# A change to a kernel

A Trainium2 kernel in raw Bass. Each change is traced through the code before it is run; then its result is given, and at the end why.

## The inputs

From the reference program:

~~~python
kernel_name = 'mk_xattn_ffn_d1_seqx_r4_75c39f'
~~~

The reference program's inputs, by name, type and shape:

~~~text
x: float32 [8, 256, 512]
ctx_2048: float32 [8, 256, 512]
L0_xattn_theta_w: float32 [128, 256]
L0_xattn_theta_b: float32 [128]
L0_xattn_phi_w: float32 [128, 256]
L0_xattn_phi_b: float32 [128]
L0_xattn_g_w: float32 [128, 256]
L0_xattn_g_b: float32 [128]
L0_xattn_ln_gamma: float32 [128, 512]
L0_xattn_ln_beta: float32 [128, 512]
L0_xattn_out_w: float32 [256, 128]
L0_xattn_out_b: float32 [256]
L0_ffn_gate_w: float32 [32, 512]
L0_ffn_w_gate: float32 [32, 512, 192]
L0_ffn_w_up: float32 [32, 512, 192]
L0_ffn_w_down: float32 [32, 192, 512]
~~~

## The kernel

This version passes the check below. Parts that the changes do not touch are left out, as marked.

~~~python
from contextlib import ExitStack
import concourse.bass as bass
from concourse import mybir
F32 = mybir.dt.float32
ALU = mybir.AluOpType
ACT = mybir.ActivationFunctionType
AX_X = mybir.AxisListType.X
P = 128
EPS = 1e-5
TOPK = 8
LOWEST = -3.0e38
F32R = mybir.dt.float32r
BF16 = mybir.dt.bfloat16
I32 = mybir.dt.int32
def build(nc, x, ctx2, theta_w, theta_b, phi_w, phi_b, g_w, g_b, gamma, beta, out_w, out_b,
          gate_w, w_gate, w_up, w_down, out):
    NB, D, T = x.shape
    L = theta_w.shape[0]
    E, H, I = w_gate.shape
    U = D // P
    NG = NB * U
    TC = T // P
    HC = H // P
    I2 = I - P
    assert L == P and H == T
    TOK = NB * D
    REGION = TOK + P
    NT = TOK * TOPK // P + E
    SPARE = E * REGION
    WCOLS = HC * 2 * I + 2 * H
    GU_END, DA_END = HC * 2 * I, HC * 2 * I + H
# ... lines 32 to 34 left out
    with ExitStack() as es:
        def sb(name, shape, dt=F32):
            return es.enter_context(nc.sbuf_tensor(name, shape, dt))
        def sem(name):
            return es.enter_context(nc.semaphore(name))
        bank = [es.enter_context(nc.psum_tensor(f"bank{i}", [P, 512], F32)) for i in range(8)]
        THETA, PHI, GPROJ, ATT = 4, 5, 6, 7
# ... lines 42 to 73 left out
        xg = prob[:, 0:2, :]
        y_sb = prob[:, 2:4, :]
# ... lines 76 to 98 left out
        ones_b = sb("ones_b", [P, P], BF16)
        rowbase_i = sb("rowbase_i", [P, E], I32)
        rowbase = sb("rowbase", [P, E])
        lane_i = sb("lane_i", [P, 1], I32)
        lane = sb("lane", [P, 1])
        tile_no_i = sb("tile_no_i", [E, NT], I32)
        tile_no = sb("tile_no", [E, NT])
        neg_half = sb("neg_half", [P, U])
# ... lines 107 to 120 left out
        wsum = sb("wsum", [P, U])
        wrec = sb("wrec", [P, U])
        zero_rows = sb("zero_rows", [P, H])
        pad_slot = sb("pad_slot", [P, E], I32)
        pad_now = [sb(f"pad_now{i}", [P, 1], I32) for i in range(2)]
        n_col = sb("n_col", [E, 1])
        n_cmp = sb("n_cmp", [E, TOK // P])
        n_tile0 = sb("n_tile0", [E, 1])
        n_tile = sb("n_tile", [E, 1], BF16)
        cum_col = sb("cum_col", [E, 1])
        cum_row = sb("cum_row", [1, E], I32)
# ... lines 132 to 136 left out
        x_row = sb("x_row", [1, NT], I32)
        expert_of = sb("expert_of", [1, NT], I32)
        half_of = sb("half_of", [1, NT], I32)
        w_raw = sb("w_raw", [P, 2, WCOLS])
        w_hi = sb("w_hi", [P, 2, WCOLS], F32R)
        w_lo = sb("w_lo", [P, 2, WCOLS], F32R)
# ... lines 143 to 147 left out
        x_sorted = nc.dram_tensor("x_sorted", [SPARE + P, H], F32, kind="Internal").ap()
        y_sorted = nc.dram_tensor("y_sorted", [NT * P, H], F32, kind="Internal").ap()
# ... lines 150 to 159 left out
        var1_ready varh_ready var2_ready consts_i consts_f
        count_done n_col_ready n_cmp_ready n_tile0_ready n_tile_ready cum_done cum_ready past_ready owner_done
        owner_ready row_f_ready tables_ready
        pad_copied pad_zeroed hi_split expert_ready gu_done xT_done xT_hi_ready xT_lo_ready sil_ready act_ready
        actT_done aT_hi_ready aT_lo_ready aB_hi_ready y_done y_evac
        dve_passed pool_passed sp_passed combined out_stored before_done delta_ready y_key_ready y_key8_ready y_slots_ready""".split()
        S = {n: sem(n) for n in names}
        raw_loaded = [sem("raw_loaded0"), sem("raw_loaded1")]
        xg_loaded = [sem("xg_loaded0"), sem("xg_loaded1")]
        y_stored = [sem("y_stored0"), sem("y_stored1")]
        y_got_loaded = [sem("y_got_loaded0"), sem("y_got_loaded1")]
        block = es.enter_context(nc.Block())
        def wait(eng, name, value):
            if type(value) is not int or value > 0:
                eng.wait_ge(S[name], value)
        def wait_apart(eng, passed, *waits):
            for on, value in waits:
                if type(value) is not int or value > 0:
                    eng.wait_ge(on, value)
                    eng.sem_inc(S[passed], 1)
        def run_steps(eng, step):
            step(-1, False, False, True)
            step(0, False, True, True)
            step(1, True, True, True)
            with eng.Fori(2, NB - 1) as b:
                step(b, True, True, True)
            step(NB - 1, True, True, False)
            step(NB, True, False, False)
        def run_tiles(eng, step):
            step(0, 0, False, True, False)
            step(1, 1, True, True, False)
            step(2, 0, True, True, False)
            with eng.Fori(1, NT // 2 - 1) as pair:
                step(2 * pair + 1, 1, True, True, True)
                step(2 * pair + 2, 0, True, True, True)
            step(NT - 1, 1, True, False, True)
            step(NT, 0, True, False, True)
        def half(j, odd):
            return j // 2 if type(j) is int else (j - odd) // 2
        @block.sync
        def _(sp):
            def load_batch(b):
                sp.dma_start(x_all[:, bass.ds(U * b, U), :], x_v[:, bass.ds(U * b, U), :]).then_inc(S["batch_loaded"], 16)
                sp.dma_start(ctx_all[:, bass.ds(U * b, U), :], ctx_v[:, bass.ds(U * b, U), :]).then_inc(S["batch_loaded"], 16)
            load_batch(0)
            with sp.Fori(1, NB) as b:
                sp.wait_ge(S["batch_loaded"], 32 * b)
                load_batch(b)
            sp.wait_ge(S["tables_ready"], 2)
            sp.wait_ge(S["scattered"], 16 * U * TOPK * NB)
            sp.wait_ge(S["spare_zeroed"], 16)
            def load_tile(j, s, first):
                e = sp.value_load(expert_of[0:1, bass.ds(j, 1)], min_val=0, max_val=E - 1)
                row = sp.value_load(x_row[0:1, bass.ds(j, 1)], min_val=0, max_val=SPARE)
                wait_apart(sp, "sp_passed", (S["expert_ready"], e + 1), (S["xT_done"], 0 if first else j - 1))
                sp.dma_start(xg[:, s, :], x_sorted[bass.ds(row, P), :]).then_inc(xg_loaded[s], 16)
            def store_tile(j, s):
                wait_apart(sp, "sp_passed", (S["y_evac"], j + 1))
                sp.dma_start(y_sorted[bass.ds(P * j, P), :], y_sb[:, s, :]).then_inc(y_stored[s], 16)
            load_tile(0, 0, True)
            load_tile(1, 1, True)
            with sp.Fori(1, NT // 2) as pair:
                for s in range(2):
                    load_tile(2 * pair + s, s, False)
                    store_tile(2 * pair + s - 2, s)
            for s in range(2):
                store_tile(NT - 2 + s, s)
            for g in range(NG):
                sp.wait_ge(S["combined"], TOPK * (g + 1))
                sp.dma_start(out_v[:, g, :], x_all[:, g, :]).then_inc(S["out_stored"], 16)
            sp.wait_ge(S["out_stored"], 16 * NG)
        @block.gpsimd
        def _(pool):
            pool.memset(ident[:], 0.0).then_inc(S["const_zero"], 1)
            pool.memset(mean_mat[:], 1.0 / P).then_inc(S["const_ready"], 1)
            pool.memset(eps[:], EPS).then_inc(S["const_ready"], 1)
            pool.wait_ge(S["const_zero"], 1)
            pool.affine_select(out=ident[:], in_=ident[:], compare_op=ALU.not_equal, fill=1.0, base=0,
                               pattern=[[-1, P]], channel_multiplier=1).then_inc(S["const_ready"], 1)
            pool.memset(ones_b[:], 1.0).then_inc(S["const_ready"], 1)
            pool.memset(neg_half[:], -0.5).then_inc(S["const_ready"], 1)
            pool.memset(mask_sum[:], 0.0).then_inc(S["const_ready"], 1)
            pool.memset(zero_rows[:], 0.0).then_inc(S["const_ready"], 1)
            pool.iota(rowbase_i[:], [[REGION, E]], base=0, channel_multiplier=0).then_inc(S["consts_i"], 1)
            pool.iota(lane_i[:], [[0, 1]], base=0, channel_multiplier=1).then_inc(S["consts_i"], 1)
            pool.iota(tile_no_i[:], [[1, NT]], base=0, channel_multiplier=0).then_inc(S["consts_i"], 1)
            pool.wait_ge(S["const_ready"], 7)
            pool.wait_ge(S["consts_i"], 3)
            pool.affine_select(out=tri[:], in_=ones_b[:], compare_op=ALU.is_gt, fill=0.0, base=0,
                               pattern=[[1, P]], channel_multiplier=-1).then_inc(S["consts_f"], 1)
            pool.affine_select(out=tri_incl[:], in_=ones_b[0:E, 0:E], compare_op=ALU.is_ge, fill=0.0, base=0,
                               pattern=[[1, E]], channel_multiplier=-1).then_inc(S["consts_f"], 1)
            pool.tensor_copy(rowbase[:], rowbase_i[:]).then_inc(S["consts_f"], 1)
            pool.tensor_copy(lane[:], lane_i[:]).then_inc(S["consts_f"], 1)
            pool.tensor_copy(tile_no[:], tile_no_i[:]).then_inc(S["consts_f"], 1)
            pool.dma_start(x_sorted[SPARE:SPARE + P, :], zero_rows[:]).then_inc(S["spare_zeroed"], 16)
            def load_raw(e, s):
                gate_up = w_raw[:, s, 0:GU_END].rearrange("p (c i) -> p c i", c=HC)
                pool.dma_start(gate_up[:, :, 0:I], w_gate[bass.ds(e, 1), :, :].rearrange("a (c p) i -> p (a c) i", p=P)).then_inc(raw_loaded[s], 16)
                pool.dma_start(gate_up[:, :, I:2 * I], w_up[bass.ds(e, 1), :, :].rearrange("a (c p) i -> p (a c) i", p=P)).then_inc(raw_loaded[s], 16)
                pool.dma_start(w_raw[:, s, GU_END:DA_END], w_down[bass.ds(e, 1), 0:P, :].rearrange("a p h -> (a p) h")).then_inc(raw_loaded[s], 16)
                for at in (0, I2):
                    pool.dma_start(w_raw[at:at + I2, s, DA_END:WCOLS], w_down[bass.ds(e, 1), P:I, :].rearrange("a p h -> (a p) h")).then_inc(raw_loaded[s], 16)
            load_raw(0, 0)
            load_raw(1, 1)
            def pow_rstd(var, out_, ready, n, done):
                pool.wait_ge(S[ready], n)
                pool.tensor_tensor(out_, var, neg_half[:, 0:var.shape[1]], ALU.pow).then_inc(S[done], 1)
            def add_ctx(b):
                pool.wait_ge(S["xn1_ready"], b + 1)
                pool.wait_ge(S["batch_loaded"], 32 * b + 32)
                xs = x_all[:, bass.ds(U * b, U), :]
                pool.tensor_tensor(xs, xs, ctx_all[:, bass.ds(U * b, U), :], ALU.add).then_inc(S["xc_ready"], 1)
            def scatter(b, u):
                wait_apart(pool, "pool_passed", (S["slots_ready"], b + 1))
                for k in range(TOPK):
                    pool.indirect_dma_start(out=x_sorted, out_offset=bass.IndirectOffsetOnAxis(ap=slots[:, u, k:k + 1], axis=0),
                                            in_=xn2[:, u, :], in_offset=None).then_inc(S["scattered"], 16)
            def step(b, prev, cur, nxt, old=True):
                if nxt:
                    pow_rstd(var1[:], rstd1[:], "var1_ready", b + 2, "rstd1_ready")
                if prev and old:
                    scatter(b - 2, 0)
                if prev:
                    pow_rstd(varh[:], rstdh[:], "varh_ready", b, "rstdh_ready")
                if prev and old:
                    scatter(b - 2, 1)
                if cur:
                    add_ctx(b)
                if prev:
                    pow_rstd(var2[:], rstd2[:], "var2_ready", b, "rstd2_ready")
            step(-1, False, False, True)
            step(0, False, True, True)
            step(1, True, True, True, old=False)
            with pool.Fori(2, NB - 1) as b:
                step(b, True, True, True)
            step(NB - 1, True, True, False)
            step(NB, True, False, False)
            for u in range(U):
                scatter(NB - 1, u)
            def zero_padding(e, s):
                wait_apart(pool, "pool_passed", (S["pad_zeroed"], 16 * e - 16))
                pool.tensor_copy(pad_now[s][:], pad_slot[:, bass.ds(e, 1)]).then_inc(S["pad_copied"], 1)
                wait_apart(pool, "pool_passed", (S["pad_copied"], e + 1))
                pool.indirect_dma_start(out=x_sorted, out_offset=bass.IndirectOffsetOnAxis(ap=pad_now[s][:], axis=0),
                                        in_=zero_rows[:], in_offset=None).then_inc(S["pad_zeroed"], 16)
            def split(e, s, pair, reuse, more):
                free = pool.value_load(cum_row[0:1, bass.ds(e - 2, 1)], min_val=1, max_val=NT) if reuse else 0
                wait_apart(pool, "pool_passed", (raw_loaded[s], 80 * pair + 80), (S["y_done"], free))
                pool.tensor_copy(w_hi[:, s, :], w_raw[:, s, :]).then_inc(S["hi_split"], 1)
                pool.wait_ge(S["hi_split"], e + 1)
                pool.wait_ge(S["pad_zeroed"], 16 * e + 16)
                pool.tensor_tensor(w_lo[:, s, :], w_raw[:, s, :], w_hi[:, s, :].bitcast(F32), ALU.subtract).then_inc(S["expert_ready"], 1)
                if more:
                    pool.wait_ge(S["expert_ready"], e + 1)
                    load_raw(e + 2, s)
            pool.wait_ge(S["tables_ready"], 2)
            for s in range(2):
                zero_padding(s, s)
                split(s, s, 0, False, True)
            with pool.Fori(1, E // 2 - 1) as pair:
                for s in range(2):
                    zero_padding(2 * pair + s, s)
                    split(2 * pair + s, s, pair, True, True)
            for s in range(2):
                zero_padding(E - 2 + s, s)
                split(E - 2 + s, s, E // 2 - 1, True, False)
            pool.wait_ge(y_stored[0], 16 * (NT // 2))
            pool.wait_ge(y_stored[1], 16 * (NT // 2))
            pool.wait_ge(S["y_slots_ready"], 1)
            for g in range(NG):
                if g >= 2:
                    pool.wait_ge(S["combined"], TOPK * (g - 1))
                for k in range(TOPK):
                    pool.indirect_dma_start(out=y_got[:, g % 2, k, :], out_offset=None, in_=y_sorted,
                                            in_offset=bass.IndirectOffsetOnAxis(ap=slots_all[:, g, k:k + 1], axis=0)).then_inc(y_got_loaded[g % 2], 16)
        @block.scalar
        def _(act_e):
# ... lines 338 to 343 left out
            act_e.dma_start(ph_b[:], phi_b.rearrange("(l a) -> l a", a=1)).then_inc(S["vec_loaded"], 16)
            act_e.dma_start(gb_row[:], g_b.rearrange("(a l) -> a l", a=1).to_broadcast([P, L])).then_inc(S["vec_loaded"], 16)
            with nc.allow_non_contiguous_dma(reason="256 biases, once"):
                act_e.dma_start(o_b[:], out_b.rearrange("(u p) -> p u", p=P)).then_inc(S["vec_loaded"], 16)
# ... lines 348 to 351 left out
            def step(b, prev, cur, nxt):
                if cur:
                    if prev:
                        act_e.wait_ge(S["pt_done"], TC * b)
                    for t in range(TC):
                        act_e.wait_ge(S["rowmax_ready"], TC * b + t + 1)
                        act_e.activation(prob[:, t, :], bank[t][:], ACT.Exp, bias=nmax[:, t:t + 1],
                                         accum_out=esum[:, t:t + 1]).then_inc(S["exp_ready"], 1)
                if prev:
                    act_e.wait_ge(S["hB_ready"], b)
                    wait(act_e, "outp_done", U * b - U)
                    act_e.activation(hR[:], hB[:], ACT.Relu).then_inc(S["h_ready"], 1)
                if nxt:
                    if cur:
                        act_e.wait_ge(S["scores_done"], TC * b + TC)
                    act_e.wait_ge(S["theta_done"], b + 2)
                    act_e.activation(thX[:], bank[THETA][:], ACT.Identity, bias=th_b[:]).then_inc(S["theta_ready"], 1)
                    act_e.wait_ge(S["phi_done"], b + 2)
                    act_e.activation(phX[:], bank[PHI][:], ACT.Identity, bias=ph_b[:]).then_inc(S["phi_ready"], 1)
                if cur:
                    if prev:
                        act_e.wait_ge(S["pv_done"], b)
                    for s in (0, 2):
                        act_e.wait_ge(S["pt_done"], TC * b + s + 1)
                        act_e.activation(probT[:, s, :], bank[s % 2][:], ACT.Copy).then_inc(S["pt_act"], 1)
                if prev:
                    for u in range(U):
                        act_e.wait_ge(S["xnT_done"], U * b - U + u + 1)
                        wait(act_e, "logits_done", U * b - U)
                        act_e.activation(xnTb[:, u, :, :], bank[2 + u][:].rearrange("p (c t) -> p c t", c=HC), ACT.Copy).then_inc(S["xnT_ready"], 1)
                    act_e.wait_ge(S["zl_ready"], b)
                    wait(act_e, "hit_w_ready", b - 1)
                    act_e.activation(ez[:], zl[:], ACT.Exp).then_inc(S["ez_ready"], 1)
            run_steps(act_e, step)
            def xT_hi_part(j, s, first):
                act_e.wait_ge(S["xT_done"], j + 1)
                if not first:
                    act_e.wait_ge(S["gu_done"], j - 1)
                act_e.activation(xT_hi[:, s, :], bank[s][:], ACT.Copy).then_inc(S["xT_hi_ready"], 1)
            def ffn(j, s, prev, nxt, old):
                o = 1 - s
                if prev:
                    act_e.wait_ge(S["actT_done"], j)
                    if old:
                        act_e.wait_ge(S["y_done"], j - 2)
                    act_e.activation(aA_hi[:, o, :], bank[4 + o][:, 0:P], ACT.Copy).then_inc(S["aT_hi_ready"], 1)
                    act_e.activation(aB[0:I2, o, :], bank[4 + o][0:I2, P:2 * P], ACT.Copy).then_inc(S["aB_hi_ready"], 1)
                if not (type(j) is int and j == NT):
                    act_e.wait_ge(S["gu_done"], j + 1)
                    if old:
                        act_e.wait_ge(S["act_ready"], j - 1)
                    act_e.activation(sil[:, s, :], bank[2 + s][:, 0:I], ACT.Silu).then_inc(S["sil_ready"], 1)
                if nxt:
                    xT_hi_part(j + 1, o, not prev)
                if prev:
                    act_e.wait_ge(S["y_done"], j)
                    if old:
                        act_e.wait_ge(y_stored[o], 16 * half(j - 1, o))
                    act_e.activation(y_sb[:, o, :], bank[6 + o][:], ACT.Copy).then_inc(S["y_evac"], 1)
            xT_hi_part(0, 0, True)
            run_tiles(act_e, ffn)
        @block.vector
        def _(dve):
            for k in range(3):
                dve.wait_ge(S["wT_done"], k + 1)
                dve.tensor_copy(projT[:, k, :, :], bank[k][:, 0:U * L].rearrange("p (u l) -> p u l", u=U)).then_inc(S["wT_ready"], 1)
            dve.wait_ge(S["wT_done"], 5)
            dve.tensor_copy(outT[:], bank[3][:, 0:D]).then_inc(S["wT_ready"], 1)
            dve.tensor_copy(gateT[:], bank[4][:, 0:HC * E].rearrange("p (c e) -> p c e", c=HC)).then_inc(S["wT_ready"], 1)
            dve.wait_ge(S["vec_loaded"], 16 * 6)
            dve.wait_ge(S["consts_f"], 5)
            def step(b, prev, cur, nxt):
                if nxt:
                    wait_apart(dve, "dve_passed", (S["batch_loaded"], 32 * b + 64))
                    for u in range(U):
                        dve.bn_stats(bn1[:, u, :], x_all[:, bass.ds(U * b + U + u, 1), :].rearrange("p a t -> p (a t)")).then_inc(S["bn1_done"], 1)
                    wait_apart(dve, "dve_passed", (S["bn1_done"], U * b + 2 * U))
                    for u in range(U):
                        m = dve.bn_aggr(mv1[:, u, :], bn1[:, u, :])
                    m.then_inc(S["mv1_ready"], 1)
                    dve.wait_ge(S["mv1_ready"], b + 2)
                    dve.tensor_scalar(var1[:], mv1[:, :, 1], EPS, None, ALU.add).then_inc(S["var1_ready"], 1)
                if cur:
                    for t in range(TC):
# ... lines 436 to 484 left out
                if prev:
# ... lines 486 to 530 left out
                    dve.tensor_tensor(wk_all[:, bass.ds(U * b - U, U), :], wk[:],
                                      wrec[:].rearrange("p (u a) -> p u a", a=1).to_broadcast([P, U, TOPK]), ALU.mult).then_inc(S["w_ready"], 1)
                if cur:
                    dve.wait_ge(S["pv_done"], b + 1)
                    dve.bn_stats(bnO[:], bank[ATT][:]).then_inc(S["bnO_done"], 1)
                    wait_apart(dve, "dve_passed", (S["bnO_done"], b + 1))
                    dve.bn_aggr(mvO[:], bnO[:]).then_inc(S["bnO_ready"], 1)
                if nxt:
                    dve.wait_ge(S["g_done"], b + 2)
                    dve.tensor_tensor(gX[:], bank[GPROJ][:].rearrange("p (s l) -> p s l", s=TC),
                                      gb_row[:].rearrange("p (a l) -> p a l", a=1).to_broadcast([P, TC, L]), ALU.add).then_inc(S["gx_ready"], 1)
                if cur:
                    dve.wait_ge(S["mm1_done"], b + 1)
                    dve.wait_ge(S["bnO_ready"], b + 1)
                    dve.tensor_copy(mu[:], bank[PHI][:, 0:1]).then_inc(S["mu_ready"], 1)
                    dve.wait_ge(S["mu_ready"], b + 1)
                    dve.tensor_tensor(dmu[:], mvO[:, 0:1], mu[:], ALU.subtract).then_inc(S["dmu_ready"], 1)
                    dve.wait_ge(S["dmu_ready"], b + 1)
                    dve.scalar_tensor_tensor(vO[:], dmu[:], dmu[:], mvO[:, 1:2], ALU.mult, ALU.add).then_inc(S["v_ready"], 1)
            run_steps(dve, step)
            dve.wait_ge(S["w_ready"], NB)
            dve.wait_ge(S["count_done"], 2)
            dve.scalar_tensor_tensor(pad_slot[:], bank[0][:, 0:E], lane[:], rowbase[:], ALU.add, ALU.add).then_inc(S["tables_ready"], 1)
            dve.tensor_copy(n_col[:], bank[1][0:E, 0:1]).then_inc(S["n_col_ready"], 1)
            dve.wait_ge(S["n_col_ready"], 1)
            dve.tensor_scalar(n_cmp[:], tile_no[:, 0:TOK // P], float(P), n_col[:], ALU.mult, ALU.is_lt).then_inc(S["n_cmp_ready"], 1)
            dve.wait_ge(S["n_cmp_ready"], 1)
            dve.tensor_reduce(n_tile0[:], n_cmp[:], AX_X, ALU.add).then_inc(S["n_tile0_ready"], 1)
            dve.wait_ge(S["n_tile0_ready"], 1)
            dve.tensor_scalar(n_tile[:], n_tile0[:], 1.0, None, ALU.max).then_inc(S["n_tile_ready"], 1)
            dve.tensor_scalar(n_tile_b[:], ones_b[0:E, :], n_tile0[:], 1.0, ALU.mult, ALU.max).then_inc(S["n_tile_ready"], 1)
            dve.wait_ge(S["cum_done"], 1)
            dve.tensor_copy(cum_col[:], bank[2][0:E, 0:1]).then_inc(S["cum_ready"], 1)
            dve.tensor_copy(cum_row[:], bank[3][0:1, 0:E]).then_inc(S["cum_ready"], 1)
            dve.wait_ge(S["cum_ready"], 2)
            dve.tensor_scalar(past[:], tile_no[:], cum_col[:], None, ALU.is_ge).then_inc(S["past_ready"], 1)
            dve.wait_ge(S["owner_done"], 1)
            dve.tensor_copy(owner[:], bank[4][0:1, 0:NT]).then_inc(S["owner_ready"], 1)
            dve.tensor_scalar(owner_row[:], bank[4][0:1, 0:NT], float(REGION), None, ALU.mult).then_inc(S["owner_ready"], 1)
            dve.tensor_tensor(tile_in[:], tile_no[0:1, :], bank[5][0:1, 0:NT], ALU.subtract).then_inc(S["owner_ready"], 1)
            dve.wait_ge(S["owner_ready"], 3)
            dve.tensor_scalar(expert_of[:], owner[:], float(E - 1), None, ALU.min).then_inc(S["owner_ready"], 1)
            dve.scalar_tensor_tensor(row_f[:], tile_in[:], float(P), owner_row[:], ALU.mult, ALU.add).then_inc(S["row_f_ready"], 1)
            dve.wait_ge(S["owner_ready"], 4)
            dve.tensor_scalar(half_of[:], expert_of[:], 1, None, ALU.bitwise_and)
            dve.wait_ge(S["row_f_ready"], 1)
            dve.tensor_scalar(x_row[:], row_f[:], float(SPARE), None, ALU.min).then_inc(S["tables_ready"], 1)
            def xT_lo_part(j, s, first):
                dve.wait_ge(S["xT_hi_ready"], j + 1)
                if not first:
                    dve.wait_ge(S["gu_done"], j - 1)
                dve.tensor_tensor(xT_lo[:, s, :], bank[s][:], xT_hi[:, s, :].bitcast(F32), ALU.subtract).then_inc(S["xT_lo_ready"], 1)
            def ffn(j, s, prev, nxt, old):
                o = 1 - s
                if prev:
                    dve.wait_ge(S["aT_hi_ready"], j)
                    if old:
                        dve.wait_ge(S["y_done"], j - 2)
                    dve.wait_ge(S["aB_hi_ready"], j)
                    dve.tensor_tensor(aA_lo[:, o, :], bank[4 + o][:, 0:P], aA_hi[:, o, :].bitcast(F32), ALU.subtract)
                    dve.tensor_tensor(aB[I2:2 * I2, o, :], bank[4 + o][0:I2, P:2 * P], aB[0:I2, o, :].bitcast(F32), ALU.subtract).then_inc(S["aT_lo_ready"], 1)
                if not (type(j) is int and j == NT):
                    dve.wait_ge(S["sil_ready"], j + 1)
                    if old:
                        dve.wait_ge(S["actT_done"], j - 1)
                    dve.tensor_tensor(act[:, s, :], sil[:, s, :], bank[2 + s][:, I:2 * I], ALU.mult).then_inc(S["act_ready"], 1)
                if nxt:
                    xT_lo_part(j + 1, o, not prev)
            dve.wait_ge(S["before_done"], 1)
            dve.scalar_tensor_tensor(delta[:], bank[6][:, 0:E], float(P), rowbase[:], ALU.mult, ALU.subtract).then_inc(S["delta_ready"], 1)
            dve.wait_ge(S["delta_ready"], 1)
            dve.tensor_tensor(key_all[:], key_all[:], delta[:].rearrange("p (a e) -> p a e", a=1).to_broadcast([P, NG, E]), ALU.add).then_inc(S["y_key_ready"], 1)
            dve.wait_ge(S["y_key_ready"], 1)
            for g in range(NG):
                m = dve.max(y_key8[:, g, :], key_all[:, g, :])
            m.then_inc(S["y_key8_ready"], 1)
            dve.wait_ge(S["y_key8_ready"], 1)
            dve.tensor_scalar(slots_all[:], y_key8[:], -1.0, None, ALU.add).then_inc(S["y_slots_ready"], 1)
            xT_lo_part(0, 0, True)
            run_tiles(dve, ffn)
            for g in range(NG):
                dve.wait_ge(y_got_loaded[g % 2], 16 * TOPK * (g // 2 + 1))
                for k in range(TOPK):
                    if k:
                        dve.wait_ge(S["combined"], TOPK * g + k)
                    dve.scalar_tensor_tensor(x_all[:, g, :], y_got[:, g % 2, k, :], wk_all[:, g, k:k + 1], x_all[:, g, :],
                                             ALU.mult, ALU.add).then_inc(S["combined"], 1)
        @block.tensor
        def _(pe):
            pe.wait_ge(S["const_ready"], 7)
            pe.wait_ge(S["consts_f"], 5)
            pe.wait_ge(S["proj_loaded"], 48)
            for k in range(3):
                for u in range(U):
# ... lines 625 to 634 left out
            pe.wait_ge(S["wT_ready"], 5)
            def step(b, prev, cur, nxt):
                if cur:
                    pe.wait_ge(S["theta_ready"], b + 1)
# ... lines 639 to 680 left out
                    def pv(s):
                        pe.wait_ge(S["pt_act" if s % 2 == 0 else "pt_dve"], 2 * b + s // 2 + 1)
                        return pe.matmul(bank[ATT][:], gX[:, s, :], probT[:, s, :], start=(s == 0), stop=(s == TC - 1))
# ... lines 684 to 723 left out
            pe.wait_ge(S["past_ready"], 1)
            pe.wait_ge(S["key0_ready"], NB)
            pe.matmul(bank[4][0:1, 0:NT], ones_b[0:E, 0:1], past[:], start=True, stop=True)
            pe.matmul(bank[5][0:1, 0:NT], n_tile[:], past[:], start=True, stop=True).then_inc(S["owner_done"], 1)
            pe.matmul(bank[6][:, 0:E], n_tile_b[:], tri[0:E, 0:E], start=True, stop=True).then_inc(S["before_done"], 1)
            pe.wait_ge(S["tables_ready"], 2)
            def transpose_x(j, s, pair, first):
                pe.wait_ge(xg_loaded[s], 16 * pair + 16)
                if not first:
                    pe.wait_ge(S["xT_lo_ready"], j - 1)
                for c in range(HC):
                    m = pe.transpose(bank[s][:, c * P:(c + 1) * P], xg[:, s, c * P:(c + 1) * P], ident[:])
                m.then_inc(S["xT_done"], 1)
            def ffn(j, s, prev, nxt, old):
                o = 1 - s
                if prev:
                    pe.wait_ge(S["act_ready"], j)
                    if old:
                        pe.wait_ge(S["aT_lo_ready"], j - 2)
                    pe.transpose(bank[4 + o][:, 0:P], act[:, o, 0:P], ident[:])
                    pe.transpose(bank[4 + o][0:I2, P:2 * P], act[:, o, P:I], ident[:]).then_inc(S["actT_done"], 1)
                if not (type(j) is int and j == NT):
                    e = pe.value_load(expert_of[0:1, bass.ds(j, 1)], min_val=0, max_val=E - 1)
                    h = pe.value_load(half_of[0:1, bass.ds(j, 1)], min_val=0, max_val=1)
                    pe.wait_ge(S["expert_ready"], e + 1)
                    pe.wait_ge(S["xT_hi_ready"], j + 1)
                    if old:
                        pe.wait_ge(S["act_ready"], j - 1)
                    out_gu = bank[2 + s][:, 0:2 * I]
                    def gate_up(w, c):
                        return w[:, bass.ds(h, 1), c * 2 * I:(c + 1) * 2 * I].rearrange("p a i -> p (a i)")
                    for c in range(HC):
                        pe.matmul(out_gu, xT_hi[:, s, c * P:(c + 1) * P], gate_up(w_hi, c), start=(c == 0), stop=False)
                        pe.matmul(out_gu, xT_hi[:, s, c * P:(c + 1) * P], gate_up(w_lo, c), start=False, stop=False)
                    pe.wait_ge(S["xT_lo_ready"], j + 1)
                    for c in range(HC):
                        m = pe.matmul(out_gu, xT_lo[:, s, c * P:(c + 1) * P], gate_up(w_hi, c), start=False, stop=(c == HC - 1))
                    m.then_inc(S["gu_done"], 1)
                if nxt:
                    transpose_x(j + 1, o, half(j + 1, o), not prev)
                if prev:
                    h = pe.value_load(half_of[0:1, bass.ds(j - 1, 1)], min_val=0, max_val=1)
                    pe.wait_ge(S["aT_hi_ready"], j)
                    pe.wait_ge(S["aT_lo_ready"], j)
                    if old:
                        pe.wait_ge(S["y_evac"], j - 2)
                    def down(w, rows, lo, hi):
                        return w[0:rows, bass.ds(h, 1), lo:hi].rearrange("p a i -> p (a i)")
                    out_y = bank[6 + o][:]
                    pe.matmul(out_y, aA_hi[:, o, :], down(w_hi, P, GU_END, DA_END), start=True, stop=False)
                    pe.matmul(out_y, aA_hi[:, o, :], down(w_lo, P, GU_END, DA_END), start=False, stop=False)
                    pe.matmul(out_y, aB[0:I2, o, :], down(w_lo, I2, DA_END, WCOLS), start=False, stop=False)
                    pe.matmul(out_y, aA_lo[:, o, :], down(w_hi, P, GU_END, DA_END), start=False, stop=False)
                    pe.matmul(out_y, aB[:, o, :], down(w_hi, P, DA_END, WCOLS), start=False, stop=True).then_inc(S["y_done"], 1)
            transpose_x(0, 0, 0, True)
            run_tiles(pe, ffn)
_INS = ['x', 'ctx_2048', 'L0_xattn_theta_w', 'L0_xattn_theta_b', 'L0_xattn_phi_w', 'L0_xattn_phi_b', 'L0_xattn_g_w', 'L0_xattn_g_b',
        'L0_xattn_ln_gamma', 'L0_xattn_ln_beta', 'L0_xattn_out_w', 'L0_xattn_out_b', 'L0_ffn_gate_w', 'L0_ffn_w_gate', 'L0_ffn_w_up',
        'L0_ffn_w_down']
_OUTS = [((8, 256, 512), 'float32')]
def kernel(**inputs):
# ... lines 785 to 790 left out
    for name in _INS:
        a = _np.ascontiguousarray(inputs[name])
        arrays[f"in_{name}_dram"] = a
        args.append(nc.dram_tensor(f"in_{name}_dram", a.shape, _mybir.dt.from_np(a.dtype), kind="ExternalInput").ap())
    for i, (shape, dtype) in enumerate(_OUTS):
        dt = _mybir.dt.from_np(_np.dtype(dtype))
        args.append(nc.dram_tensor(f"out_{i}_dram", shape, dt, kind="ExternalOutput").ap())
# ... lines 798 to 802 left out
~~~

## The check

Each version is built for the chip and then run in the instruction-level simulator with its race detector on. The run must end, and the outputs must be finite and agree with the reference within bounds. A version can fail by a data race, a semaphore race, a deadlock, NaN or inf, wrong values, a read of memory that it has not written, or a refusal by the build. The simulator fills memory that was never written with NaN and refuses most reads of bytes that still belong to an earlier tile. The race detector takes semaphore waits and drains, with what follows from them, as order. Queue order serves between TensorE's matmuls and transposes, except in the row-tile case below; on another engine it does not order a compute instruction's write after an earlier compute instruction's read, whatever the distance. It also counts as data races, when nothing orders them, two engines on one PSUM bank and 32-partition quadrant, reads included; two matmuls from different row tiles of one tiling mode into one bank and quadrant; and two Pool instructions in which different Q7 cores both read or both write the same 16 partitions, the cores being counted from each operand's start partition. A wait on an engine's compute instruction covers its earlier compute instructions. Most reads of SBUF or PSUM bytes last written under another tensor's name are refused, padding included.

## Change 1, to the kernel above

~~~diff
--- before.py
+++ after.py
@@ -99,8 +99,6 @@
         ones_b = sb("ones_b", [P, P], BF16)
         rowbase_i = sb("rowbase_i", [P, E], I32)
         rowbase = sb("rowbase", [P, E])
-        lane_i = sb("lane_i", [P, 1], I32)
-        lane = sb("lane", [P, 1])
         tile_no_i = sb("tile_no_i", [E, NT], I32)
         tile_no = sb("tile_no", [E, NT])
         neg_half = sb("neg_half", [P, U])
@@ -121,8 +119,7 @@
         wsum = sb("wsum", [P, U])
         wrec = sb("wrec", [P, U])
         zero_rows = sb("zero_rows", [P, H])
-        pad_slot = sb("pad_slot", [P, E], I32)
-        pad_now = [sb(f"pad_now{i}", [P, 1], I32) for i in range(2)]
+        pad_row = sb("pad_row", [1, E], I32)
         n_col = sb("n_col", [E, 1])
         n_cmp = sb("n_cmp", [E, TOK // P])
         n_tile0 = sb("n_tile0", [E, 1])
@@ -160,9 +157,9 @@
         var1_ready varh_ready var2_ready consts_i consts_f
         count_done n_col_ready n_cmp_ready n_tile0_ready n_tile_ready cum_done cum_ready past_ready owner_done
         owner_ready row_f_ready tables_ready
-        pad_copied pad_zeroed hi_split expert_ready gu_done xT_done xT_hi_ready xT_lo_ready sil_ready act_ready
+        pad_first pad_zeroed hi_split expert_ready gu_done xT_done xT_hi_ready xT_lo_ready sil_ready act_ready
         actT_done aT_hi_ready aT_lo_ready aB_hi_ready y_done y_evac
-        dve_passed pool_passed sp_passed combined out_stored before_done delta_ready y_key_ready y_key8_ready y_slots_ready""".split()
+        dve_passed pool_passed act_passed combined out_stored before_done delta_ready y_key_ready y_key8_ready y_slots_ready""".split()
         S = {n: sem(n) for n in names}
         raw_loaded = [sem("raw_loaded0"), sem("raw_loaded1")]
         xg_loaded = [sem("xg_loaded0"), sem("xg_loaded1")]
@@ -189,9 +186,11 @@
             step(0, 0, False, True, False)
             step(1, 1, True, True, False)
             step(2, 0, True, True, False)
-            with eng.Fori(1, NT // 2 - 1) as pair:
+            with eng.Fori(1, NT // 2 - 2) as pair:
                 step(2 * pair + 1, 1, True, True, True)
                 step(2 * pair + 2, 0, True, True, True)
+            step(NT - 3, 1, True, True, True)
+            step(NT - 2, 0, True, True, True)
             step(NT - 1, 1, True, False, True)
             step(NT, 0, True, False, True)
         def half(j, odd):
@@ -201,29 +200,33 @@
             def load_batch(b):
                 sp.dma_start(x_all[:, bass.ds(U * b, U), :], x_v[:, bass.ds(U * b, U), :]).then_inc(S["batch_loaded"], 16)
                 sp.dma_start(ctx_all[:, bass.ds(U * b, U), :], ctx_v[:, bass.ds(U * b, U), :]).then_inc(S["batch_loaded"], 16)
+            def load_raw(e, s):
+                gate_up = w_raw[:, s, 0:GU_END].rearrange("p (c i) -> p c i", c=HC)
+                sp.dma_start(gate_up[:, :, 0:I], w_gate[bass.ds(e, 1), :, :].rearrange("a (c p) i -> p (a c) i", p=P)).then_inc(raw_loaded[s], 16)
+                sp.dma_start(gate_up[:, :, I:2 * I], w_up[bass.ds(e, 1), :, :].rearrange("a (c p) i -> p (a c) i", p=P)).then_inc(raw_loaded[s], 16)
+                sp.dma_start(w_raw[:, s, GU_END:DA_END], w_down[bass.ds(e, 1), 0:P, :].rearrange("a p h -> (a p) h")).then_inc(raw_loaded[s], 16)
+                for at in (0, I2):
+                    sp.dma_start(w_raw[at:at + I2, s, DA_END:WCOLS], w_down[bass.ds(e, 1), P:I, :].rearrange("a p h -> (a p) h")).then_inc(raw_loaded[s], 16)
             load_batch(0)
-            with sp.Fori(1, NB) as b:
+            sp.wait_ge(S["batch_loaded"], 32)
+            load_batch(1)
+            load_raw(0, 0)
+            load_raw(1, 1)
+            with sp.Fori(2, NB) as b:
                 sp.wait_ge(S["batch_loaded"], 32 * b)
                 load_batch(b)
+            for e in (2, 3):
+                sp.wait_ge(S["expert_ready"], e - 1)
+                load_raw(e, e % 2)
+            sp.wait_ge(S["const_ready"], 7)
             sp.wait_ge(S["tables_ready"], 2)
-            sp.wait_ge(S["scattered"], 16 * U * TOPK * NB)
-            sp.wait_ge(S["spare_zeroed"], 16)
-            def load_tile(j, s, first):
-                e = sp.value_load(expert_of[0:1, bass.ds(j, 1)], min_val=0, max_val=E - 1)
-                row = sp.value_load(x_row[0:1, bass.ds(j, 1)], min_val=0, max_val=SPARE)
-                wait_apart(sp, "sp_passed", (S["expert_ready"], e + 1), (S["xT_done"], 0 if first else j - 1))
-                sp.dma_start(xg[:, s, :], x_sorted[bass.ds(row, P), :]).then_inc(xg_loaded[s], 16)
-            def store_tile(j, s):
-                wait_apart(sp, "sp_passed", (S["y_evac"], j + 1))
-                sp.dma_start(y_sorted[bass.ds(P * j, P), :], y_sb[:, s, :]).then_inc(y_stored[s], 16)
-            load_tile(0, 0, True)
-            load_tile(1, 1, True)
-            with sp.Fori(1, NT // 2) as pair:
+            for e in range(E):
+                row = sp.value_load(pad_row[0:1, e:e + 1], min_val=0, max_val=SPARE - P)
+                sp.dma_start(x_sorted[bass.ds(row, P), :], zero_rows[:]).then_inc(S["pad_first" if e < 2 else "pad_zeroed"], 16)
+            with sp.Fori(2, E // 2) as pair:
                 for s in range(2):
-                    load_tile(2 * pair + s, s, False)
-                    store_tile(2 * pair + s - 2, s)
-            for s in range(2):
-                store_tile(NT - 2 + s, s)
+                    sp.wait_ge(S["expert_ready"], 2 * pair + s - 1)
+                    load_raw(2 * pair + s, s)
             for g in range(NG):
                 sp.wait_ge(S["combined"], TOPK * (g + 1))
                 sp.dma_start(out_v[:, g, :], x_all[:, g, :]).then_inc(S["out_stored"], 16)
@@ -241,27 +244,16 @@
             pool.memset(mask_sum[:], 0.0).then_inc(S["const_ready"], 1)
             pool.memset(zero_rows[:], 0.0).then_inc(S["const_ready"], 1)
             pool.iota(rowbase_i[:], [[REGION, E]], base=0, channel_multiplier=0).then_inc(S["consts_i"], 1)
-            pool.iota(lane_i[:], [[0, 1]], base=0, channel_multiplier=1).then_inc(S["consts_i"], 1)
             pool.iota(tile_no_i[:], [[1, NT]], base=0, channel_multiplier=0).then_inc(S["consts_i"], 1)
             pool.wait_ge(S["const_ready"], 7)
-            pool.wait_ge(S["consts_i"], 3)
+            pool.wait_ge(S["consts_i"], 2)
             pool.affine_select(out=tri[:], in_=ones_b[:], compare_op=ALU.is_gt, fill=0.0, base=0,
                                pattern=[[1, P]], channel_multiplier=-1).then_inc(S["consts_f"], 1)
             pool.affine_select(out=tri_incl[:], in_=ones_b[0:E, 0:E], compare_op=ALU.is_ge, fill=0.0, base=0,
                                pattern=[[1, E]], channel_multiplier=-1).then_inc(S["consts_f"], 1)
             pool.tensor_copy(rowbase[:], rowbase_i[:]).then_inc(S["consts_f"], 1)
-            pool.tensor_copy(lane[:], lane_i[:]).then_inc(S["consts_f"], 1)
             pool.tensor_copy(tile_no[:], tile_no_i[:]).then_inc(S["consts_f"], 1)
             pool.dma_start(x_sorted[SPARE:SPARE + P, :], zero_rows[:]).then_inc(S["spare_zeroed"], 16)
-            def load_raw(e, s):
-                gate_up = w_raw[:, s, 0:GU_END].rearrange("p (c i) -> p c i", c=HC)
-                pool.dma_start(gate_up[:, :, 0:I], w_gate[bass.ds(e, 1), :, :].rearrange("a (c p) i -> p (a c) i", p=P)).then_inc(raw_loaded[s], 16)
-                pool.dma_start(gate_up[:, :, I:2 * I], w_up[bass.ds(e, 1), :, :].rearrange("a (c p) i -> p (a c) i", p=P)).then_inc(raw_loaded[s], 16)
-                pool.dma_start(w_raw[:, s, GU_END:DA_END], w_down[bass.ds(e, 1), 0:P, :].rearrange("a p h -> (a p) h")).then_inc(raw_loaded[s], 16)
-                for at in (0, I2):
-                    pool.dma_start(w_raw[at:at + I2, s, DA_END:WCOLS], w_down[bass.ds(e, 1), P:I, :].rearrange("a p h -> (a p) h")).then_inc(raw_loaded[s], 16)
-            load_raw(0, 0)
-            load_raw(1, 1)
             def pow_rstd(var, out_, ready, n, done):
                 pool.wait_ge(S[ready], n)
                 pool.tensor_tensor(out_, var, neg_half[:, 0:var.shape[1]], ALU.pow).then_inc(S[done], 1)
@@ -288,42 +280,29 @@
                     add_ctx(b)
                 if prev:
                     pow_rstd(var2[:], rstd2[:], "var2_ready", b, "rstd2_ready")
+            def split(e, s, pair, reuse):
+                free = pool.value_load(cum_row[0:1, bass.ds(e - 2, 1)], min_val=1, max_val=NT) if reuse else 0
+                wait_apart(pool, "pool_passed", (raw_loaded[s], 80 * pair + 80), (S["y_done"], free))
+                hi = w_hi[:, s, :].rearrange("p (a h) -> p a h", h=H)
+                pool.tensor_tensor(hi, w_raw[:, s, :].rearrange("p (a h) -> p a h", h=H),
+                                   zero_rows[:].rearrange("p (a h) -> p a h", a=1).to_broadcast([P, WCOLS // H, H]), ALU.add).then_inc(S["hi_split"], 1)
+                pool.wait_ge(S["hi_split"], e + 1)
+                pool.tensor_tensor(w_lo[:, s, :], w_raw[:, s, :], w_hi[:, s, :].bitcast(F32), ALU.subtract).then_inc(S["expert_ready"], 1)
             step(-1, False, False, True)
             step(0, False, True, True)
+            split(0, 0, 0, False)
             step(1, True, True, True, old=False)
+            split(1, 1, 0, False)
             with pool.Fori(2, NB - 1) as b:
                 step(b, True, True, True)
             step(NB - 1, True, True, False)
             step(NB, True, False, False)
             for u in range(U):
                 scatter(NB - 1, u)
-            def zero_padding(e, s):
-                wait_apart(pool, "pool_passed", (S["pad_zeroed"], 16 * e - 16))
-                pool.tensor_copy(pad_now[s][:], pad_slot[:, bass.ds(e, 1)]).then_inc(S["pad_copied"], 1)
-                wait_apart(pool, "pool_passed", (S["pad_copied"], e + 1))
-                pool.indirect_dma_start(out=x_sorted, out_offset=bass.IndirectOffsetOnAxis(ap=pad_now[s][:], axis=0),
-                                        in_=zero_rows[:], in_offset=None).then_inc(S["pad_zeroed"], 16)
-            def split(e, s, pair, reuse, more):
-                free = pool.value_load(cum_row[0:1, bass.ds(e - 2, 1)], min_val=1, max_val=NT) if reuse else 0
-                wait_apart(pool, "pool_passed", (raw_loaded[s], 80 * pair + 80), (S["y_done"], free))
-                pool.tensor_copy(w_hi[:, s, :], w_raw[:, s, :]).then_inc(S["hi_split"], 1)
-                pool.wait_ge(S["hi_split"], e + 1)
-                pool.wait_ge(S["pad_zeroed"], 16 * e + 16)
-                pool.tensor_tensor(w_lo[:, s, :], w_raw[:, s, :], w_hi[:, s, :].bitcast(F32), ALU.subtract).then_inc(S["expert_ready"], 1)
-                if more:
-                    pool.wait_ge(S["expert_ready"], e + 1)
-                    load_raw(e + 2, s)
             pool.wait_ge(S["tables_ready"], 2)
-            for s in range(2):
-                zero_padding(s, s)
-                split(s, s, 0, False, True)
-            with pool.Fori(1, E // 2 - 1) as pair:
+            with pool.Fori(1, E // 2) as pair:
                 for s in range(2):
-                    zero_padding(2 * pair + s, s)
-                    split(2 * pair + s, s, pair, True, True)
-            for s in range(2):
-                zero_padding(E - 2 + s, s)
-                split(E - 2 + s, s, E // 2 - 1, True, False)
+                    split(2 * pair + s, s, pair, True)
             pool.wait_ge(y_stored[0], 16 * (NT // 2))
             pool.wait_ge(y_stored[1], 16 * (NT // 2))
             pool.wait_ge(S["y_slots_ready"], 1)
@@ -383,13 +362,25 @@
                     wait(act_e, "hit_w_ready", b - 1)
                     act_e.activation(ez[:], zl[:], ACT.Exp).then_inc(S["ez_ready"], 1)
             run_steps(act_e, step)
+            act_e.wait_ge(S["tables_ready"], 2)
+            act_e.wait_ge(S["scattered"], 16 * U * TOPK * NB)
+            act_e.wait_ge(S["spare_zeroed"], 16)
+            act_e.wait_ge(S["pad_first"], 16 * 2)
+            def load_tile(j, s):
+                row = act_e.value_load(x_row[0:1, bass.ds(j, 1)], min_val=0, max_val=SPARE)
+                act_e.dma_start(xg[:, s, :], x_sorted[bass.ds(row, P), :]).then_inc(xg_loaded[s], 16)
             def xT_hi_part(j, s, first):
                 act_e.wait_ge(S["xT_done"], j + 1)
                 if not first:
                     act_e.wait_ge(S["gu_done"], j - 1)
                 act_e.activation(xT_hi[:, s, :], bank[s][:], ACT.Copy).then_inc(S["xT_hi_ready"], 1)
+            def store_tile(j, s):
+                wait_apart(act_e, "act_passed", (S["y_evac"], j + 1))
+                act_e.dma_start(y_sorted[bass.ds(P * j, P), :], y_sb[:, s, :]).then_inc(y_stored[s], 16)
             def ffn(j, s, prev, nxt, old):
                 o = 1 - s
+                if not (type(j) is int and j < 2):
+                    store_tile(j - 2, s)
                 if prev:
                     act_e.wait_ge(S["actT_done"], j)
                     if old:
@@ -403,13 +394,20 @@
                     act_e.activation(sil[:, s, :], bank[2 + s][:, 0:I], ACT.Silu).then_inc(S["sil_ready"], 1)
                 if nxt:
                     xT_hi_part(j + 1, o, not prev)
+                    if not (type(j) is int and j + 3 >= NT):
+                        load_tile(j + 3, o)
                 if prev:
                     act_e.wait_ge(S["y_done"], j)
                     if old:
                         act_e.wait_ge(y_stored[o], 16 * half(j - 1, o))
                     act_e.activation(y_sb[:, o, :], bank[6 + o][:], ACT.Copy).then_inc(S["y_evac"], 1)
+            load_tile(0, 0)
+            load_tile(1, 1)
+            act_e.wait_ge(S["pad_zeroed"], 16 * (E - 2))
             xT_hi_part(0, 0, True)
+            load_tile(2, 0)
             run_tiles(act_e, ffn)
+            store_tile(NT - 1, 1)
         @block.vector
         def _(dve):
             for k in range(3):
@@ -419,7 +417,7 @@
             dve.tensor_copy(outT[:], bank[3][:, 0:D]).then_inc(S["wT_ready"], 1)
             dve.tensor_copy(gateT[:], bank[4][:, 0:HC * E].rearrange("p (c e) -> p c e", c=HC)).then_inc(S["wT_ready"], 1)
             dve.wait_ge(S["vec_loaded"], 16 * 6)
-            dve.wait_ge(S["consts_f"], 5)
+            dve.wait_ge(S["consts_f"], 4)
             def step(b, prev, cur, nxt):
                 if nxt:
                     wait_apart(dve, "dve_passed", (S["batch_loaded"], 32 * b + 64))
@@ -550,7 +548,7 @@
             run_steps(dve, step)
             dve.wait_ge(S["w_ready"], NB)
             dve.wait_ge(S["count_done"], 2)
-            dve.scalar_tensor_tensor(pad_slot[:], bank[0][:, 0:E], lane[:], rowbase[:], ALU.add, ALU.add).then_inc(S["tables_ready"], 1)
+            dve.tensor_tensor(pad_row[:], bank[0][0:1, 0:E], rowbase[0:1, :], ALU.add).then_inc(S["tables_ready"], 1)
             dve.tensor_copy(n_col[:], bank[1][0:E, 0:1]).then_inc(S["n_col_ready"], 1)
             dve.wait_ge(S["n_col_ready"], 1)
             dve.tensor_scalar(n_cmp[:], tile_no[:, 0:TOK // P], float(P), n_col[:], ALU.mult, ALU.is_lt).then_inc(S["n_cmp_ready"], 1)
@@ -618,7 +616,7 @@
         @block.tensor
         def _(pe):
             pe.wait_ge(S["const_ready"], 7)
-            pe.wait_ge(S["consts_f"], 5)
+            pe.wait_ge(S["consts_f"], 4)
             pe.wait_ge(S["proj_loaded"], 48)
             for k in range(3):
                 for u in range(U):
@@ -736,15 +734,17 @@
                 m.then_inc(S["xT_done"], 1)
             def ffn(j, s, prev, nxt, old):
                 o = 1 - s
-                if prev:
+                if not (type(j) is int and j == NT):
+                    e = pe.value_load(expert_of[0:1, bass.ds(j, 1)], min_val=0, max_val=E - 1)
+                    h = pe.value_load(half_of[0:1, bass.ds(j, 1)], min_val=0, max_val=1)
+                if prev:
+                    h_prev = pe.value_load(half_of[0:1, bass.ds(j - 1, 1)], min_val=0, max_val=1)
                     pe.wait_ge(S["act_ready"], j)
                     if old:
                         pe.wait_ge(S["aT_lo_ready"], j - 2)
                     pe.transpose(bank[4 + o][:, 0:P], act[:, o, 0:P], ident[:])
                     pe.transpose(bank[4 + o][0:I2, P:2 * P], act[:, o, P:I], ident[:]).then_inc(S["actT_done"], 1)
                 if not (type(j) is int and j == NT):
-                    e = pe.value_load(expert_of[0:1, bass.ds(j, 1)], min_val=0, max_val=E - 1)
-                    h = pe.value_load(half_of[0:1, bass.ds(j, 1)], min_val=0, max_val=1)
                     pe.wait_ge(S["expert_ready"], e + 1)
                     pe.wait_ge(S["xT_hi_ready"], j + 1)
                     if old:
@@ -762,13 +762,12 @@
                 if nxt:
                     transpose_x(j + 1, o, half(j + 1, o), not prev)
                 if prev:
-                    h = pe.value_load(half_of[0:1, bass.ds(j - 1, 1)], min_val=0, max_val=1)
                     pe.wait_ge(S["aT_hi_ready"], j)
                     pe.wait_ge(S["aT_lo_ready"], j)
                     if old:
                         pe.wait_ge(S["y_evac"], j - 2)
                     def down(w, rows, lo, hi):
-                        return w[0:rows, bass.ds(h, 1), lo:hi].rearrange("p a i -> p (a i)")
+                        return w[0:rows, bass.ds(h_prev, 1), lo:hi].rearrange("p a i -> p (a i)")
                     out_y = bank[6 + o][:]
                     pe.matmul(out_y, aA_hi[:, o, :], down(w_hi, P, GU_END, DA_END), start=True, stop=False)
                     pe.matmul(out_y, aA_hi[:, o, :], down(w_lo, P, GU_END, DA_END), start=False, stop=False)
~~~

### Trace

**1. Hunks in order.**
- Names: `lane_i`, `lane`, `pad_slot` and `pad_now` go. `pad_row [1,E]` I32 arrives. `pad_copied` becomes `pad_first`, `sp_passed` becomes `act_passed`.
- `run_tiles`: the loop ends one pair earlier, and steps NT-3 and NT-2 are unrolled.
- SP: takes `load_raw` and writes the padding directly at `pad_row`. Tile loads and stores leave it.
- Pool: loses the lane iota and copy, the padding and the raw loads. `split` uses a `tensor_tensor` add with broadcast `zero_rows`; splits 0 and 1 move into the attention phase.
- ACT: takes `load_tile` and `store_tile`.
- DVE: writes `pad_row`; `consts_f` waits drop to 4. PE: the same wait drop, with `value_load`s moved earlier and `h_prev` added.

**2. Constant counts.** `consts_i` has two increments left (rowbase_i, tile_no_i), and Pool waits 2. `consts_f` has tri, tri_incl, rowbase and tile_no, so 4, as DVE and PE wait. `const_ready` still counts mean_mat, eps, ident select, ones_b, neg_half, mask_sum and zero_rows, which is 7. SP waits 7 before its DMAs read `zero_rows`. The counts agree.

**3. Sizes.** D=256, T=H=512 and NB=8 give U=2, HC=4, NG=16, TOK=2048, REGION=2176. `aB[I2:2*I2]` beside `aB[:, o, :]`, used with P rows of weights, gives I2=64 and I=192. WCOLS = 4·384+1024 = 2560 = 5·512, so the rearrange by `h=H` divides evenly. SBUF falls slightly.

**4. Padding rows.** Each `pad_row[e]` is bank 0's count plus e·2176. A count is at most 2048, so the largest row is (E-1)·2176+2048 = SPARE-P, equal to `max_val`. The 128 rows stay in region e. Can they meet a scatter? Scatters fill rows below the count and padding starts at the count, as `pad_slot` did with lane 0. The bytes are disjoint, so no order is needed. The matmul filling bank 0 is partly left out; partition 0 was already used as the base for lane 0. That every partition holds the same count is not visible, but lane p starting at the same base is what contiguous padding requires.

**5. Who writes `pad_row`?** DVE's `tensor_tensor` has one PSUM input and one SBUF input, which is legal by the Trainium skill's PSUM page (at most one tensor input from PSUM). It raises `tables_ready` first; `x_row` raises it second. SP waits 2 before `value_load`. PE writes bank 0 again only after `tables_ready` 2. Closed.

**6. Padding before reads.** `pad_first` receives two DMAs and ACT waits 32. Tile 0 is expert 0's; tile 1 is expert 0's or 1's, because every expert has at least one tile. Only these load early. ACT then waits `pad_zeroed` 16·(E-2), exactly the total of the rest, before `load_tile(2, 0)`. A last partial tile ends no later than count+127, and an empty expert reads rows 0..127, all padded. Surplus tiles clamp to SPARE, guarded by `spare_zeroed`. All scatters are awaited. Waiting for a full total leaves no partial-count ambiguity.

**7. Raw loads on SP.** Each load adds 5·16=80 to `raw_loaded[s]`.
- e=0,1 are issued early; Pool waits 80.
- e=2 waits `expert_ready` 1, raised by split 0's subtraction, which followed a wait on its hi instruction; both readers of slot 0 are done.
- e=3 waits 2. Pair 2 gives e=4 waiting 3; the last, e=E-1, waits E-2.

Pool waits 80·pair+80, so pair 1 needs 160. New increments come only after the earlier wait was passed, so `raw_loaded` has no semaphore race. The two `at` DMAs fill partitions 0..63 and 64..127, so all of `w_raw` is written. Types match, so HWDGE casts nothing.

**8. Early splits.** Do `split(0, ...)` and `split(1, ...)` need anything late? `free` is Python 0, so only `raw_loaded` is waited. SP reaches those loads after two batches, so Pool cannot block on them. `w_hi` and `w_lo` are their own allocations; whether left-out lines 143 to 147 make views of them is not shown. The add takes F32 inputs and writes F32R, like the existing `w_lo` instruction. `zero_rows` was awaited through `const_ready`. The two Pool instructions are separated by `hi_split` e+1, and operands all start at partition 0.

**9. Later splits.** The loop covers e=2..E-1. e=2 waits `y_done` ≥ cum_row[0], so every matmul of expert 0 is complete before half 0 is rewritten. `cum_row` is covered by `tables_ready` 2.

**10. Tile range.** Loop pairs 1..NT/2-3 give steps 3..NT-4, then NT-3 (slot 1), NT-2 (0), NT-1 (1), NT (0). The old loop ended at NT-2, so the sequence is unchanged, on DVE and PE as well.

**11. Tile loads on ACT.** Loads 0, 1 and 2 are issued first; step j issues j+3. Step 0 loads 3, a middle step 7 loads 10, and step NT-4 loads NT-1; the unrolled steps skip. Total: NT. Is slot o free? `xT_hi_part(j+1, o)` first waited `xT_done` ≥ j+2, so PE has read tile j+1 from that slot. PE had also passed its `xg_loaded[o]` wait, so the next 16 cannot meet that wait. `load_tile(2, 0)` follows `xT_done` 1. The `prob` view was last read by attention transposes, covered by `tables_ready`, behind PE's later matmuls.

**12. Stores on ACT.** Step 2 stores tile 0 and waits `y_evac` 1; step 9 stores tile 7 and waits 8; step NT stores NT-2; the tail stores NT-1 and waits NT. The evacuation at step j overwrites tile j-3's slot and waits 16·half(j-1,o): at j=3 that is 16, and store 0 was issued in step 2. At j=NT it is 16·(NT/2-1) on slot 1, whose store NT-3 went out in step NT-1. Pool's final NT/2 per slot is met.

**13. Cycle.** PE at step j needs tile j+1, loaded by ACT in step j-2, so there is prefetch slack. For the first tile of expert e, PE waits `expert_ready`, while Pool needs `y_done` cum_row[e-2]. Expert e-1 has at least one tile, so cum_row[e-2] ≤ j-1, and y_done j-1 was issued in step j-1. SP's load for e needs only `expert_ready` e-1. The padding on SP waits for DVE's tables and splits 0 and 1, none of which waits on ACT's tile phase. No cycle.

**14. PE registers.** `e`, `h` and `h_prev` read tables finished before `tables_ready` 2; `half_of` precedes the raising DVE instruction, which covers it. `gate_up` uses h of j, `down` uses h of j-1. Nothing is mixed. SP unrolls E `value_load`s; register pressure there cannot be settled from the printed lines.

**15. Weighing.** No fault follows. The riskiest new access is the ACT load of tile j+3 into `xg[:, o, :]`, closed by `act_e.wait_ge(S["xT_done"], j + 1)` inside `xT_hi_part(j + 1, o, ...)`. Padding visibility is closed by `act_e.wait_ge(S["pad_zeroed"], 16 * (E - 2))`. Residual doubt lies in left-out views and register allocation. The forecast is a pass.

Verdict before the run: it passes the check (chance of passing: 85 in 100).

### Result

The version passed the check.

## Why change 1 passed

A near version deadlocked:

~~~text
DeadlockException: Deadlock detected!
simulate(): machine quiescent with 6 timeline(s) still parked — deadlock:
  Core 0: ACT waits for an instruction of its own.
  The program has branches, so an instruction said to be still to come may never run.
  Core 0: ACT is stuck at I-1729 (Activation, kernel.py:403): y_stored0 (Sem216) is 0 and must be >= 16. ACT I-1738 (DMACopy, kernel.py:379) would add 16, but comes 3 instructions after this wait, on the same engine; 2 more instructions would add to it.
[cut]
~~~

From that version to this one:

~~~diff
--- before.py
+++ after.py
@@ -380,5 +380,5 @@
             def ffn(j, s, prev, nxt, old):
                 o = 1 - s
-                if old:
+                if not (type(j) is int and j < 2):
                     store_tile(j - 2, s)
                 if prev:
~~~

The place most easily broken is tile 0's store, now queued on ACT, the engine that also waits for it. `run_tiles` passes `old=False` at step 2 and `old=True` from step 3. At step 3 (`s=1`, `o=0`) ACT waits `y_stored[0]` for `16 * half(2, 0)` = 16 before it evacuates tile 2 into slot 0. Only the store of tile 0 can supply that 16, and it must be queued ahead of that wait; this code's site for it is step 2.

`if not (type(j) is int and j < 2):` runs `store_tile(0, 0)` there. The near version's `if old:` skips it. Step 3 then stores tile 1 from slot 1, which adds nothing to `y_stored[0]`. Slot 0's next store, tile 2's, belongs to step 4, behind the wait. The message says this: `y_stored0` is 0 and must be at least 16, while ACT's I-1738 "comes 3 instructions after this wait, on the same engine". The printed code has three slot-0 store sites left, one in the loop and those of steps NT-2 and NT, which fits I-1738 plus "2 more instructions".

The rule comes from the code and the message: an engine executing its stream in order cannot pass a wait that only its own later instruction satisfies. In the old kernel SP issued the stores from its own loop, starting with tile 0, so ACT's wait had an independent supplier. A chip run of the near version is not run.

The trace in hindsight. The forecast was right. Step 12 decided it: it stores tile 0 at step 2, recounts the step 3 wait as 16, and checks the last slot-1 wait, 16·(NT/2-1), against the store of NT-3 in step NT-1. Those numbers recount correctly, as do the load range in step 11 and the loop bounds in step 10. Step 4 (bank 0's fill), step 8 (possible views of the weight buffers) and step 11 (the last readers of `prob`) rested partly on left-out lines. The pass settles, for the simulator, the doubts about views and about registers for SP's unrolled `value_load`s. Step 13 did not name ACT waiting on its own store as a cycle; step 12 had closed it.

To carry over. When DMA stores move onto the engine that also waits for their completion, list for each slot which store meets the first wait, and check that its guard lets it be issued before that wait, especially in peeled first steps where a flag such as `old` is still false.
